# A change to a kernel

A Trainium2 kernel in raw Bass. Each change is traced through the code before it is run; then its result is given, and at the end why.

## The inputs

The reference program's inputs, by name, type and shape:

~~~text
L0_attn_a_x: float32 [4, 512, 128]
L0_attn_a_W1: float32 [128, 256]
L0_attn_a_b1: float32 [256]
L0_attn_a_W2: float32 [128, 256]
L0_attn_a_b2: float32 [256]
L0_attn_a_conv_w: float32 [256, 4]
L0_attn_a_conv_b: float32 [256]
L0_attn_a_A_log: float32 [256, 16]
L0_attn_a_x_proj_w: float32 [256, 96]
L0_attn_a_dt_proj_w: float32 [64, 256]
L0_attn_a_dt_proj_b: float32 [256]
L0_attn_a_D_skip: float32 [256]
L0_attn_a_Wo: float32 [256, 128]
L0_attn_a_bo: float32 [128]
L0_attn_b_Wqkv: float32 [384, 128]
L0_attn_b_bqkv: float32 [384]
L0_attn_b_Wd: float32 [128, 128]
L0_attn_b_bd: float32 [128]
L0_ffn_ln1_g: float32 [128]
L0_ffn_ln1_b: float32 [128]
L0_ffn_ln2_g: float32 [128]
L0_ffn_ln2_b: float32 [128]
L0_ffn_wq: float32 [128, 128]
L0_ffn_bq: float32 [128]
L0_ffn_wk: float32 [128, 128]
L0_ffn_bk: float32 [128]
L0_ffn_wv: float32 [128, 128]
L0_ffn_bv: float32 [128]
L0_ffn_wo: float32 [128, 128]
L0_ffn_bo: float32 [128]
L0_ffn_gate_w: float32 [128, 8]
L0_ffn_gate_b: float32 [8]
L0_ffn_w1: float32 [8, 128, 512]
L0_ffn_b1: float32 [8, 512]
L0_ffn_w2: float32 [8, 512, 128]
L0_ffn_b2: float32 [8, 128]
~~~

## The kernel

This version passes the check below. Parts that the changes do not touch are left out, as marked.

~~~python
from contextlib import ExitStack, contextmanager
from itertools import zip_longest
import numpy as np
import concourse.bass as bass
import concourse.mybir as mybir
F32 = mybir.dt.float32
U32 = mybir.dt.uint32
BF16 = mybir.dt.bfloat16
ALU = mybir.AluOpType
ACT = mybir.ActivationFunctionType
AX = mybir.AxisListType
P = 128
B, S, H = 4, 512, 128
T = B * S
TPB = S // P
TILES = T // P
# ... lines 17 to 19 left out
NH, HD = 16, 8
# ... lines 21 to 105 left out
def vec(core, name, k=0, n=1):
# ... lines 107 to 113 left out
def load_phase(core, nc):
    loaded = core.sem("x_and_weights_loaded")
    core.regions_blank = core.sem("regions_blank")
# ... lines 117 to 139 left out
def mamba_phase(core, nc):
    sem, x_sb = core.sem, core.x
    core.regions_blank = nc.alloc_semaphore("regions_blank")
    with ExitStack() as ctx:
# ... lines 144 to 201 left out
        s = {n: sem("m_" + n) for n in names.split()}
        x_in = [sem("m_x_in%d" % b) for b in range(B)]
        rows_out = [sem("m_rows_out%d" % b) for b in range(B)]
        ring_in = [sem("m_ring_in%d" % i) for i in range(RING)]
# ... lines 206 to 223 left out
        with nc.Block() as block:
# ... lines 225 to 270 left out
            def _(pool):
# ... lines 272 to 274 left out
                for b in range(B):
                    tiles = slice(b * TPB, (b + 1) * TPB)
                    pool.wait_ge(s["ln_done"], b + 1)
                    nc.gpsimd.tensor_tensor(x_sb[:, tiles, :], x_sb[:, tiles, :],
                                            row(core, "m_bo").unsqueeze(1).to_broadcast([P, TPB, H]),
                                            ALU.add).then_inc(s["bias_out"], 1)
# ... lines 281 to 315 left out
            def _(act):
# ... lines 317 to 356 left out
                def steps(b):
# ... lines 358 to 362 left out
                    last.then_inc(s["z_out"], 1)
                def decline(b):
                    act.wait_ge(s["z_out"], b + 1)
# ... lines 366 to 426 left out
            def _(dve):
# ... lines 428 to 537 left out
                def add_output(b):
                    tiles = slice(b * TPB, (b + 1) * TPB)
                    dve.wait_ge(s["o_ps"], b + 1)
                    dve.wait_ge(s["bias_out"], b + 1)
# ... lines 542 to 583 left out
            def _(pe):
# ... lines 585 to 622 left out
                def project_dt(b):
                    pe.wait_ge(s["xp_sb"], b + 1)
                    if b >= 1:
                        pe.wait_ge(s["z_out"], b)
# ... lines 627 to 655 left out
                def skip_term(b):
                    if b == 0:
                        pe.wait_ge(s["diag_out"], 1)
                        pe.wait_ge(s["z_out"], B)
# ... lines 660 to 729 left out
PARTS = 3
QK_ROWS = PARTS * PARTS * HD
SHIFT_ROWS = QK_ROWS + PARTS
SHIFT_AT = 96
HEAD_COLS = 32
GROUP = P // HEAD_COLS
GROUPS = NH // GROUP
# ... lines 737 to 746 left out
def query_rows(scr):
    return scr.rearrange("i d h s -> (i d) h s").unsqueeze(1).to_broadcast([PARTS * HD, PARTS, scr.shape[2], S]).rearrange(
        "r j h s -> r j (h s)")
def query_columns(scr):
    return scr.rearrange("i d h s -> (i d) h s")
def key_rows(scr):
    return scr.rearrange("d j h s -> (d j) h s")
def rows_of_part(i):
    return slice(i * PARTS * HD, (i + 1) * PARTS * HD)
UNITS = NH * TPB
LAG = 32
QUARTERS = 4
EARLY = ((B - 1) * S - (E - 1) * P) // P
LATE = SLOTS - EARLY
IN_QUARTER = UNITS // QUARTERS
# ... lines 762 to 764 left out
STEPS = GROUPS * TPB
SCORE_BANKS = 3
MAX_BANKS = 3
STAGES = 3
V_COLS = HD + 1
V_ROW = NH * V_COLS + HEAD_COLS - V_COLS + 1
# ... lines 771 to 777 stand in the diff
        ps = ctx.enter_context(nc.psum_tensor(tag + "ps", [P, 8, 512], F32))
        MAXQ, SCORE, O_BANK, SIDE = (0, 1, 2), (3, 4, 5), 6, 7
        XT_BANK, UP_BANK, DOWN_BANK = (0, 1), (2, 3), (4, 5)
        stats = sb("stats", [P, TPB, 6])
# ... lines 782 to 785 left out
        xh = sb("xh", [P, TILES, H])
# ... lines 787 to 790 left out
        operands = sb("operands", [P, 2 * NH * S])
        ops = operands[:, :].bitcast(BF16).rearrange("p (o i h s) -> p o i h s", o=2, i=2, h=NH)
        v_op = sb("v_op", [P, 3, TPB, V_ROW])
        row_min = sb("row_min", [P, 2, NH, TPB])
        min_part = sb("min_part", [P, PARTS, IN_QUARTER], BF16)
        min_rest = sb("min_rest", [P, IN_QUARTER])
        max_part = sb("max_part", [PARTS * IN_QUARTER, QUARTERS, P], BF16)
        e_sb = sb("e", [P, 3, GROUP, S])
        o_raw = sb("o_raw", [P, S])
        z_inv = sb("z_inv", [P, TPB, GROUP])
# ... lines 801 to 806 left out
        h2n = sb("h2n", [P, TILES, ROW_COLS])
# ... lines 808 to 816 left out
        place_u = sb("place_u", [P, TILES], U32)
        count = sb("count", [P, E])
        tiles_of = sb("tiles_of", [P, E, TILES])
# ... lines 820 to 834 left out
        def reuse(n):
            late[0] += n
            return operands[:, late[0] - n:late[0]]
# ... lines 838 to 845 left out
        y_tok = reuse(TILES * H).rearrange("p (t c) -> p t c", t=TILES)
# ... lines 847 to 850 left out
        names = ("route_early rows_early_out owner_early_out scattered_first passed wall_in ones_in v_set ids_in n_stats n_mv n_var n_rstd xh_out xb_out hn_out hT_ps hT_sb qk_ps qk_sb "
                 "split v_ps v_sb parts_stored max_ps max_out m_split mT_ps m_out "
                 "s_ps e_out pv_ps o_raw_out oT_ps z_out o_out on_ps on_sb wo_ps x2_out xr_out l_stats l_mv l_var l_rstd "
                 "l_out h2_ps h2_sb lg_ps lg_out top_out tie_out rank_out pick_out hot_out hotb_out count_ps base_set "
                 "base_out sum_out picked_out placed_out place_out scattered route owner_out rows_out "
# ... lines 856 to 862 stand in the diff
        def stored(b):
            return b if b else B
        def q_op(b, rows):
            return ops[rows, b % 2, 0]
        def k_op(b, rows):
# ... lines 868 to 872 left out
        def tiles(b):
            return slice(b * TPB, (b + 1) * TPB)
        def by_tile(t):
            return t.rearrange("p (t c) -> p t c", t=TPB)
        def quarter_heads(k):
            return slice(k * GROUP, (k + 1) * GROUP)
# ... lines 879 to 882 left out
        def side_use(kind, b, k=0):
            side_uses.append((kind, b, k))
# ... lines 885 to 916 left out
        def side_left(kind, b, k):
            return {"normed": (s["hT_sb"], b + 1), "project": (s["qk_sb"], 2 * (b - 1) + k + 1), "values": (s["v_sb"], b + 1),
                    "maxima": (s["m_out"], QUARTERS * b + k + 1), "group": (s["o_out"], b * GROUPS + k + 1),
                    "attended": (s["on_sb"], b + 1), "output": (s["x2_out"], b + 1), "hidden": (s["h2_sb"], b + 1),
                    "logits": (s["lg_out"], b + 1), "ranks": (s["base_out"], b + 1)}[kind]
        def side_free(kind, b, k=0):
            i = side_uses.index((kind, b, k))
            return side_left(*side_uses[i - 1])
        QK = slice(0, QK_ROWS)
        QKS = slice(0, SHIFT_ROWS)
        with nc.Block() as block:
# ... lines 928 to 1005 left out
            def _(sp):
                def store_parts(b):
                    for j in range(PARTS):
                        sp.wait_ge(s["split"], (b - 1) * SPLIT_OPS + 2 * j + 1)
                        for i, scr in enumerate((q_scr[b, j], k_scr[b, :, j])):
                            sp.dma_start(scr.rearrange("d h s -> h d s"), part[:, i, j, :]).then_inc(s["parts_stored"], 16)
                    sp.wait_ge(s["parts_stored"], 16 * 2 * PARTS * b)
                def load_group(b, g):
                    if b >= 2:
                        sp.wait_ge(s["s_ps"], (b - 2) * UNITS + (g + 1) * GROUP * TPB)
                    heads = slice(g * GROUP, (g + 1) * GROUP)
                    sp.dma_start(q_op(b, slice(0, QK_ROWS))[:, heads, :], query_rows(q_scr[stored(b), :, :, heads, :])).then_inc(
                        op_in[b % 2][g], 16)
                    for i in range(PARTS):
                        sp.dma_start(k_op(b, rows_of_part(i))[:, heads, :], key_rows(k_scr[stored(b), :, :, heads, :])).then_inc(
# ... lines 1021 to 1030 stand in the diff
                for g in range(GROUPS):
                    load_group(0, g)
                for o in range(2):
                    sp.dma_start(k_op(o, slice(QK_ROWS, SHIFT_ROWS)),
                                 core.dram["ones"].rearrange("j (h s) -> j h s", h=NH)).then_inc(s["ones_in"], 16)
                for b in range(B):
                    shifts(b, 0)
                    shifts(b, 1)
                    if b + 1 < B:
                        store_parts(b + 1)
                        for g in range(GROUPS // 2):
                            load_group(b + 1, g)
                    shifts(b, 2)
                    if b + 1 < B:
                        for g in range(GROUPS // 2, GROUPS):
# ... lines 1046 to 1072 left out
            def _(act):
# ... lines 1074 to 1089 left out
                def exponential(b, u):
                    q, hh = u // GROUP, u % GROUP
# ... lines 1092 to 1094 left out
                    act.wait_ge(s["s_ps"], b * UNITS + u + 1)
                    nc.scalar.activation(e_sb[:, n % 3, hh, :], ps[:, SCORE[(b * UNITS + u) % SCORE_BANKS], :], ACT.Exp,
                                         scale=SCALE).then_inc(s["e_out"], 1)
# ... lines 1098 to 1104 stand in the diff
                    if b * GROUPS + g >= 1:
                        act.wait_ge(s["oT_ps"], b * GROUPS + g)
                    nc.scalar.copy(o_raw[:, :], ps[:, O_BANK, :]).then_inc(s["o_raw_out"], 1)
# ... lines 1108 to 1132 left out
                for i in range((B + 2) * UNITS):
# ... lines 1134 to 1142 left out
                    if 1 <= b <= B and u == 3:
                        leave(b - 1, GROUPS - 1)
# ... lines 1145 to 1182 left out
            def _(dve):
# ... lines 1184 to 1203 left out
                def shift_split(b, k):
                    done = SPLIT_OPS * (QUARTERS * b + k)
                    minus = row_min[:, b % 2, quarter_heads(k), :].rearrange("p h t -> p (h t)")
                    dve.wait_ge(s["max_out"], b * UNITS + (k + 1) * IN_QUARTER)
                    if done:
                        dve.wait_ge(s["mT_ps"], QUARTERS * b + k)
                    nc.vector.tensor_copy(min_part[:, 0, :], minus).then_inc(s["m_split"], 1)
                    dve.wait_ge(s["m_split"], done + 1)
                    nc.vector.tensor_tensor(min_rest[:, :], minus, min_part[:, 0, :], ALU.subtract).then_inc(s["m_split"], 1)
                    dve.wait_ge(s["m_split"], done + 2)
                    nc.vector.tensor_copy(min_part[:, 1, :], min_rest[:, :]).then_inc(s["m_split"], 1)
                    dve.wait_ge(s["m_split"], done + 3)
                    nc.vector.tensor_tensor(min_rest[:, :], min_rest[:, :], min_part[:, 1, :], ALU.subtract).then_inc(s["m_split"], 1)
                    dve.wait_ge(s["m_split"], done + 4)
                    nc.vector.tensor_copy(min_part[:, 2, :], min_rest[:, :]).then_inc(s["m_split"], 1)
                def o_of():
                    return ps[:, SIDE, :].rearrange("p (t h c) -> p t h c", t=TPB, c=HEAD_COLS)
                def divisors(b, g):
                    dve.wait_ge(s["oT_ps"], b * GROUPS + g + 1)
                    nc.vector.reciprocal(z_inv[:, :, :], o_of()[:, :, :, HD]).then_inc(s["z_out"], 1)
                def divided(b, g):
                    dve.wait_ge(s["z_out"], b * GROUPS + g + 1)
# ... lines 1226 to 1462 left out
            def _(pe):
# ... lines 1464 to 1484 left out
                def for_maximum(b, u):
                    hd, t, n = u // TPB, u % TPB, b * UNITS + u
                    if u % (GROUP * TPB) == 0:
                        pe.wait_ge(op_in[b % 2][hd // GROUP], 16 * (1 + PARTS) * (b // 2 + 1))
                    if n >= MAX_BANKS:
                        pe.wait_ge(s["max_out"], n - MAX_BANKS + 1)
                    nc.tensor.matmul(ps[:, MAXQ[n % MAX_BANKS], :], q_op(b, QK)[:, hd, t * P:(t + 1) * P],
                                     k_op(b, QK)[:, hd, :], start=True, stop=True).then_inc(s["max_ps"], 1)
                def turn_maxima(b, k):
                    pe.wait_ge(s["m_split"], SPLIT_OPS * (QUARTERS * b + k + 1))
# ... lines 1495 to 1497 left out
                def score(b, u):
# ... lines 1499 to 1502 left out
                    if u % IN_QUARTER == 0:
                        pe.wait_ge(m_in[u // IN_QUARTER], 16 * (b + 1))
# ... lines 1505 to 1507 left out
                    nc.tensor.matmul(ps[:, SCORE[n % SCORE_BANKS], :], k_op(b, QKS)[:, hd, t * P:(t + 1) * P],
                                     q_op(b, QKS)[:, hd, :], start=True, stop=True).then_inc(s["s_ps"], 1)
                def weighted(b, q):
                    g, t, n = q // TPB, q % TPB, b * STEPS + q
                    pe.wait_ge(s["e_out"], (n + 1) * GROUP)
                    if q == 0:
                        pe.wait_ge(s["v_sb"], b + 1)
                    if t == 0 and b * GROUPS + g >= 1:
                        pe.wait_ge(s["o_raw_out"], b * GROUPS + g)
# ... lines 1517 to 1521 left out
                def turn_group(b, g):
                    pe.wait_ge(s["o_raw_out"], b * GROUPS + g + 1)
                    pe.wait_ge(*side_free("group", b, g))
                    turn(SIDE, lambda t: o_raw[:, t * P:(t + 1) * P], s["oT_ps"])
                def turn_out(b):
                    pe.wait_ge(s["o_out"], (b + 1) * GROUPS)
# ... lines 1528 to 1652 left out
BLKS = P // BLK
TURNS = BLKS - 1
PADDED = GROUPS * (GROUP * HEAD_COLS + HD)
TURNED = GROUPS * (HEAD_COLS + HD)
# ... lines 1657 to 1664 left out
MT_HOOKS = (9, 10, 11, 12)
CASTS_AT = {3: ((0, 0),), 4: ((0, 1),), 5: ((1, 0),), 6: ((1, 1),), 7: ((2, 0),), 8: ((2, 1),)}
RESTS_AT = {4: ((0, 0),), 5: ((0, 1),), 6: ((1, 0),), 7: ((1, 1),)}
# ... lines 1668 to 1674 stand in the diff
            return ctx.enter_context(nc.sbuf_tensor("d_" + name, shape, dt))
        ps = ctx.enter_context(nc.psum_tensor("d_ps", [P, 8, 512], F32))
        STEP, TURN, TO_ACT, TO_DVE = (0, 1), 2, (3, 4), (5, 6, 7)
# ... lines 1678 to 1687 left out
        q_op = sb("q_op", [P, NH, S], BF16)
        k_op = sb("k_op", [P, NH, S], BF16)
        shift_rows = slice(SHIFT_AT, SHIFT_AT + PARTS)
# ... lines 1691 to 1695 left out
        max_part = sb("max_part", [PARTS * NH, P], BF16)
# ... lines 1697 to 1703 left out
        z_spread = sb("z_spread", [P, BLKS, NH])
# ... lines 1705 to 1711 left out
        mT = sb("mT", [P, 2, GROUPS, MT_COLS])
        g_pad = sb("g_pad", [P, PADDED])
        a_hop = sb("a_hop", [P, TURNED])
        a_all = sb("a_all", [P, TPB - 1, PADDED])
# ... lines 1716 to 1722 stand in the diff
        TILES_N = B * TPB
        OFF_GROUPS = [0, NH // 4, NH // 2, NH]
        DIAG_GROUPS = NH // 4
        GROUPS_OF = [DIAG_GROUPS + n for n in OFF_GROUPS]
# ... lines 1727 to 1732 left out
        def shift_in(n):
            return s["m_in_odd" if n % 2 else "m_in_even"]
        def later_tiles(n):
            b, t = bt(n)
            return b * (TPB - 1) + t
        def rows_of(t):
# ... lines 1739 to 1746 stand in the diff
        def by_group(t):
            return t.rearrange("p (g q) d -> p g q d", g=GROUPS)
        def step_bank(n):
            return ps[:, STEP[n % 2], 0:P]
        def turned_cols():
            return ps[:, TURN, 0:P].rearrange("p (q g d) -> p g q d", q=GROUP, g=GROUPS)
        def hop_span(k):
            r = (k - 1) // 2
            return slice(r * SPAN, (r + 1) * SPAN)
# ... lines 1756 to 1760 left out
        def heads_at_once(n):
            return max(1, GROUP // (n % TPB + 1)) if n % TPB < 2 else 1
# ... lines 1763 to 1823 left out
            return next((m for m in (n + 2, n + 3) if in_program(m) and place(m) == (n, h)), None)
        def later_tile_at(place, n, h):
            m = tile_at(place, n, h)
            return m if m is not None and m % TPB else None
# ... lines 1828 to 1834 stand in the diff
            b = goes_on(n, lead)
            return b if b != B else None
        act_place, dve_place = {}, {}
        def act_use(kind, n, i=0):
            act_place[kind, n, i] = len(act_place)
        def dve_use(kind, n, i=0):
            dve_place[kind, n, i] = len(dve_place)
        for n in range(-LEAD, TILES_N):
            if n >= 1:
                dve_use("output", n - 1)
            for h in range(HOOKS):
# ... lines 1846 to 1857 left out
                for i in scores_in(n, h):
                    act_use("score", n + 3, i)
# ... lines 1860 to 1868 left out
        def in_act(kind, n, i=0):
            return act_place[kind, n, i] + 1
        def in_dve(kind, n, i=0):
            return dve_place[kind, n, i] + 1
        def act_bank(kind, n, i=0):
            return ps[:, TO_ACT[act_place[kind, n, i] % 2], :]
        def dve_bank(kind, n, i=0):
            return ps[:, TO_DVE[dve_place[kind, n, i] % 3], :]
        def all_scores(n):
            return in_act("score", n, GROUPS_OF[n % TPB] - 1)
        def own_block_scores(n):
            return in_act("score", n, DIAG_GROUPS - 1)
        def all_mt(n):
            return in_act("mt", n, len(MT_HOOKS) - 1)
# ... lines 1883 to 1886 left out
        with nc.Block() as block:
            @block.gpsimd
            def _(pool):
# ... lines 1890 to 1893 left out
                def output_bias(b):
                    tiles = slice(b * TPB, (b + 1) * TPB)
                    pool.wait_ge(s["ln_done"], b + 1)
                    nc.gpsimd.tensor_tensor(x_sb[:, tiles, :], x_sb[:, tiles, :],
                                            row(core, "d_bd").unsqueeze(1).to_broadcast([P, TPB, H]),
                                            ALU.add).then_inc(s["bias_out"], 1)
                def inverse_block(n):
                    done = BLK_STEPS * n
                    pool.wait_ge(s["dve_out"], in_dve("sums_by_block", n))
                    pool.wait_ge(s["e_in"], 16 * (n + 1))
# ... lines 1904 to 1939 left out
            def _(sp):
                def store_parts(b):
                    for j in range(PARTS):
                        for i, scr in enumerate((q_scr[b, j], k_scr[b, :, j])):
                            sp.wait_ge(split_of(i), b * SPLIT_OPS + 2 * j + 1)
                            sp.dma_start(scr.rearrange("d h s -> h d s"), part[:, i, j, :]).then_inc(s["parts_stored"], 16)
                def first_queries():
                    sp.wait_ge(s["parts_stored"], 16 * 2 * PARTS)
                    sp.wait_ge(s["pad_in"], 32)
                    for piece, cols in enumerate(FIRST_COLS[:2]):
# ... lines 1950 to 1971 stand in the diff
                        own = slice(k * BLK, (k + 1) * BLK)
                        sp.dma_start(e_scr[n, k].rearrange("h i j -> i h j"), e_nat[own, n % 3, :, own]).then_inc(s["e_stored"], 16)
                    sp.wait_ge(s["e_stored"], 16 * BLKS * (n + 1))
                    if n >= 1:
                        sp.wait_ge(s["blk_step"], BLK_STEPS * (n - 1) + 1)
                    sp.dma_start(e_blk[:, :, :], e_scr[n].rearrange("k h i j -> (k h) i j")).then_inc(s["e_in"], 16)
                def inverses(n):
# ... lines 1979 to 1981 left out
                    if n >= 2:
                        sp.wait_ge(s["at_ps"], (HOPS + 1) * (n - 2) + 1)
                        sp.wait_ge(s["act_ps"], all_mt(n - 2))
                    for k in range(BLKS):
                        own = slice(k * BLK, (k + 1) * BLK)
                        sp.dma_start(xT[own, n % 2, :, own], x_scr[n, k].rearrange("h c i -> c h i")).then_inc(s["x_in"], 16)
                for i, op in enumerate((q_op, k_op)):
                    sp.dma_start(op[P // 2:P, :, :], core.dram["pad"][i].rearrange("j (h s) -> j h s", h=NH)).then_inc(
                        s["pad_in"], 16)
                for n in range(-LEAD, TILES_N):
# ... lines 1992 to 1994 left out
                        inverses(n + 1)
                    if in_program(n + 3) and (n + 3) % TPB != 0:
                        blocks_out(n + 3)
# ... lines 1998 to 2004 stand in the diff
                        store_parts(goes_on(n, 4))
                    if n == -4:
                        first_queries()
# ... lines 2008 to 2011 left out
            def _(act):
                def turned_in(b):
                    act.wait_ge(s["act_ps"], in_act("hT", b))
# ... lines 2015 to 2021 left out
                def biased(b, i):
                    act.wait_ge(s["act_ps"], in_act("qk", b, i))
# ... lines 2024 to 2028 left out
                def split_cast(b, j, i):
                    done = b * SPLIT_OPS
                    if j == 0:
                        if b < B:
                            act.wait_ge(s["rot3"], 2 * b + i + 1)
                        else:
                            act.wait_ge(s["act_out"], in_act("qk", b, i))
# ... lines 2036 to 2039 left out
                def first_keys():
                    act.wait_ge(s["parts_stored"], 16 * 2 * PARTS)
                    act.wait_ge(s["pad_in"], 32)
                    for piece, cols in enumerate(FIRST_COLS):
                        for i in range(PARTS):
                            act.dma_start(k_op[rows_of_part(i), :, cols], key_rows(k_scr[0, :, :, :, cols])).then_inc(
                                s[f"first_in{piece}"], 16)
                        if piece == 2:
                            for i in range(PARTS):
                                act.dma_start(q_op[i:QK_ROWS:PARTS, :, cols], query_columns(q_scr[0, :, :, :, cols])).then_inc(
                                    s[f"first_in{piece}"], 16)
                def own_exponential(n):
                    act.wait_ge(s["diff_out"], n + 1)
                    if n >= 4:
                        act.wait_ge(s["z_out"], n - 3)
                    nc.scalar.activation(eii[:, n % 4, :], diff[:, :], ACT.Exp, scale=SCALE).then_inc(s["eii_out"], 1)
                def exponential(n, i):
                    b, t = bt(n)
                    if i == 0 and n >= 3:
                        act.wait_ge(s["act_ps"], all_mt(n - 3))
                    if i == DIAG_GROUPS and b >= 1:
                        act.wait_ge(s["g_ps"], later_tiles(n - TPB))
                    act.wait_ge(s["act_ps"], in_act("score", n, i))
                    bank = act_bank("score", n, i)
                    if i < DIAG_GROUPS:
                        nc.scalar.activation(e_nat[:, n % 3, i * GROUP:(i + 1) * GROUP, :].rearrange("p h j -> p (h j)"), bank,
                                             ACT.Exp, scale=SCALE).then_inc(s["act_out"], 1)
                    else:
                        heads = NH // OFF_GROUPS[t]
                        g = i - DIAG_GROUPS
                        nc.scalar.activation(e_off[t][:, g * heads:(g + 1) * heads, :, :].rearrange("p h j i -> p (h j i)"),
                                             bank[:, 0:heads * t * P], ACT.Exp, scale=SCALE).then_inc(s["act_out"], 1)
                def multiplied(n, i):
                    act.wait_ge(s["act_ps"], in_act("mt", n, i))
# ... lines 2074 to 2076 left out
                def sums_leave(n):
                    act.wait_ge(s["act_ps"], in_act("sums", n))
                    if later_tiles(n) >= 2:
                        act.wait_ge(s["dve_ps"], in_dve("turned_sums", previous_later(n)))
                    nc.scalar.copy(z_off[:, :], act_bank("sums", n)[:, 0:P]).then_inc(s["act_out"], 1)
# ... lines 2082 to 2088 stand in the diff
                    if m is not None:
                        own_exponential(m)
                        shifts_leave(m)
# ... lines 2092 to 2130 left out
            def _(dve):
# ... lines 2132 to 2170 left out
                def swapped(b, i):
                    dve.wait_ge(s["act_out"], in_act("qk", b, i))
# ... lines 2173 to 2195 left out
                def maximum(n, g):
                    heads, cols = heads_at_once(n), (n % TPB + 1) * P
# ... lines 2198 to 2201 left out
                def own_difference(n):
                    b, t = bt(n)
                    dve.wait_ge(s["dve_out"], max(all_maxima(n), in_dve("own", b)))
                    if n >= 1:
                        dve.wait_ge(s["eii_out"], n)
                    nc.vector.tensor_tensor(diff[:, :], sii[:, b % 2, t, :], row_min[:, n % 2, :], ALU.add).then_inc(s["diff_out"], 1)
                def shift_split(n):
                    done = SPLIT_OPS * n
                    minus = row_min[:, n % 2, :]
                    if n >= 1:
                        dve.wait_ge(s["act_ps"], in_act("shifts", n - 1))
                    nc.vector.tensor_copy(min_part[:, 0, :], minus).then_inc(s["m_split"], 1)
                    dve.wait_ge(s["m_split"], done + 1)
                    nc.vector.tensor_tensor(min_rest[:, :], minus, min_part[:, 0, :], ALU.subtract).then_inc(s["m_split"], 1)
                    dve.wait_ge(s["m_split"], done + 2)
                    nc.vector.tensor_copy(min_part[:, 1, :], min_rest[:, :]).then_inc(s["m_split"], 1)
                    dve.wait_ge(s["m_split"], done + 3)
                    nc.vector.tensor_tensor(min_rest[:, :], min_rest[:, :], min_part[:, 1, :], ALU.subtract).then_inc(s["m_split"], 1)
                    dve.wait_ge(s["m_split"], done + 4)
                    nc.vector.tensor_copy(min_part[:, 2, :], min_rest[:, :]).then_inc(s["m_split"], 1)
                def own_values(n):
                    b, t = bt(n)
                    dve.wait_ge(s["eii_out"], n + 1)
                    dve.wait_ge(s["dve_out"], in_dve("values", b))
                    nc.vector.tensor_tensor(vn[:, n % 4, :, :], v_raw[:, b % 3, t, :, :],
                                            eii[:, n % 4, :].unsqueeze(2).to_broadcast([P, NH, HD]), ALU.mult).then_inc(s["vn_out"], 1)
                def block_sums(n, g):
                    dve.wait_ge(s["act_out"], own_block_scores(n))
                    heads = slice(g * GROUP, (g + 1) * GROUP)
                    nc.vector.tensor_reduce(z_col[:, n % 2, heads], e_nat[:, n % 3, heads, :], AX.X, ALU.add).then_inc(s["sums_out"], 1)
                def own_sum(n):
                    dve.wait_ge(s["sums_out"], GROUPS * (n + 1))
                    dve.wait_ge(s["eii_out"], n + 1)
                    nc.vector.tensor_tensor(z_col[:, n % 2, :], z_col[:, n % 2, :], eii[:, n % 4, :], ALU.add).then_inc(s["z_out"], 1)
                def off_sum(n):
                    dve.wait_ge(s["z_out"], n + 1)
# ... lines 2238 to 2242 left out
                def spread_sums(n):
                    if n % TPB:
                        dve.wait_ge(s["dve_out"], in_dve("turned_sums", n))
                    else:
                        dve.wait_ge(s["z_out"], n + 1)
                    if n >= 1:
                        dve.wait_ge(s["dve_ps"], in_dve("sums_by_block", n - 1))
                    nc.vector.tensor_tensor(z_spread[:, :, :], z_col[:, n % 2, :].unsqueeze(1).to_broadcast([P, BLKS, NH]),
                                            w["blocks"].rearrange("p (k h) -> p k h", k=BLKS), ALU.mult).then_inc(s["z_spread"], 1)
# ... lines 2252 to 2256 left out
                def add_output(n):
                    dve.wait_ge(s["dve_ps"], in_dve("output", n))
                    dve.wait_ge(s["bias_out"], n // TPB + 1)
# ... lines 2260 to 2324 left out
                def right_side(n):
                    dve.wait_ge(s["vn_out"], n + 1)
# ... lines 2327 to 2334 left out
                def turned_hop(n, k):
                    dve.wait_ge(s["at_ps"], (HOPS + 1) * n + k)
                    nc.vector.transpose(a_hop[:, :].rearrange("p (g c) -> p g c", g=GROUPS)[:, :, 0:HD],
# ... lines 2338 to 2353 left out
            def _(pe):
                def act_free(kind, n, i=0):
                    if act_place[kind, n, i] >= 2:
                        pe.wait_ge(s["act_out"], act_place[kind, n, i] - 1)
                    return act_bank(kind, n, i)
                def dve_free(kind, n, i=0):
                    if dve_place[kind, n, i] >= 3:
                        pe.wait_ge(s["dve_out"], dve_place[kind, n, i] - 2)
                    return dve_bank(kind, n, i)
                def turn_in(b):
                    pe.wait_ge(s["ln_done"], b + 1)
                    bank = act_free("hT", b)
                    for t in range(TPB):
                        last = nc.tensor.transpose(bank[:, rows_of(t)], xh[:, t, :], core.ident[:, :])
                    last.then_inc(s["act_ps"], 1)
                def project_values(b):
                    pe.wait_ge(s["act_out"], in_act("hT", b))
                    bank = dve_free("values", b)
                    for t in range(TPB):
                        last = nc.tensor.matmul(bank[:, rows_of(t)], hT[:, rows_of(t)], w["d_wqkv"][:, 2 * H:3 * H],
                                                start=True, stop=True)
                    last.then_inc(s["dve_ps"], 1)
                def project(b, i):
                    pe.wait_ge(s["act_out"], in_act("hT", b))
                    weights = w["d_wqkv"][:, i * H:(i + 1) * H] if b < B else w[("f_wq", "f_wk")[i]]
                    nc.tensor.matmul(act_free("qk", b, i), weights, hT, start=True, stop=True).then_inc(s["act_ps"], 1)
                def own_scores(b):
                    pe.wait_ge(s["prod_out"], b + 1)
                    bank = dve_free("own", b)
                    for t in range(TPB):
                        last = nc.tensor.matmul(bank[:, t * NH:(t + 1) * NH], swap[:, 0, rows_of(t)], w["head_sum"],
                                                start=True, stop=True)
                    last.then_inc(s["dve_ps"], 1)
                def for_maximum(n, g):
                    b, t = bt(n)
                    heads, cols = heads_at_once(n), (t + 1) * P
                    if n == 0 and g == 0:
# ... lines 2391 to 2398 stand in the diff
                        nc.tensor.matmul(bank[:, hh * cols:(hh + 1) * cols], q_op[0:SHIFT_AT, hd, rows_of(t)],
                                         k_op[0:SHIFT_AT, hd, 0:cols], start=(hh == 0), stop=False)
                    own = bank[:, 0:heads * cols].rearrange("p (h c) -> p h c", h=heads)[:, :, rows_of(t)]
                    nc.tensor.matmul(own, w["ident_b"], w["mask_up"].unsqueeze(1).to_broadcast([P, heads, P]),
                                     start=False, stop=True).then_inc(s["dve_ps"], 1)
                def turn_shifts(n):
                    pe.wait_ge(s["m_split"], SPLIT_OPS * (n + 1))
                    nc.tensor.matmul(act_free("shifts", n)[0:PARTS * NH, 0:P], min_part[:, :, :].rearrange("p j h -> p (j h)"),
                                     w["ident_b"], start=True, stop=True).then_inc(s["act_ps"], 1)
                def score(n, i):
                    b, t = bt(n)
                    if i == 0:
                        pe.wait_ge(shift_in(n), 16 * (n // 2 + 1))
                    bank = act_free("score", n, i)
                    own = rows_of(t)
                    if i < DIAG_GROUPS:
                        nc.tensor.matmul(bank, w["ident_b"], w["mask_diag4"], start=True, stop=False)
                        for hh in range(GROUP):
                            hd = i * GROUP + hh
                            last = nc.tensor.matmul(bank[:, hh * P:(hh + 1) * P], q_op[:, hd, own], k_op[:, hd, own],
                                                    start=False, stop=(hh == GROUP - 1))
                    else:
                        heads = NH // OFF_GROUPS[t]
                        g = i - DIAG_GROUPS
                        for hh in range(heads):
                            hd = g * heads + hh
                            for j in range(t):
                                c = (hh * t + j) * P
                                last = nc.tensor.matmul(bank[:, c:c + P], k_op[:, hd, rows_of(j)], q_op[:, hd, own],
                                                        start=True, stop=True)
                    last.then_inc(s["act_ps"], 1)
                def sums(n):
# ... lines 2431 to 2433 left out
                    for g in range(GROUPS):
                        for j in range(t):
                            for hh in range(GROUP):
                                last = nc.tensor.matmul(bank[hh * HEAD_COLS:(hh + 1) * HEAD_COLS, 0:P], w["ones_at"][:, g, :],
                                                        e_off[t][:, g * GROUP + hh, j, :], start=(g == 0 and j == 0),
                                                        stop=(g == GROUPS - 1 and j == t - 1))
                    last.then_inc(s["act_ps"], 1)
                def turn_sums(n):
                    pe.wait_ge(s["act_out"], in_act("sums", n))
                    nc.tensor.transpose(dve_free("turned_sums", n)[:, 0:P], z_off[:, :], core.ident[:, :]).then_inc(
                        s["dve_ps"], 1)
                def sums_by_block(n):
                    pe.wait_ge(s["z_spread"], n + 1)
                    nc.tensor.matmul(dve_free("sums_by_block", n)[:, 0:BLK], z_spread[:, :, :].rearrange("p k h -> p (k h)"),
                                     w["in_block"], start=True, stop=True).then_inc(s["dve_ps"], 1)
                def multiplied(n, i):
# ... lines 2450 to 2452 left out
                    for r in range(SPANS):
                        first = r * SPAN
                        for q in range(GROUP):
                            hd = i * GROUP + q
# ... lines 2457 to 2459 left out
                    last.then_inc(s["act_ps"], 1)
# ... lines 2461 to 2529 left out
                def hop(n, k):
# ... lines 2531 to 2535 left out
                    for g in range(GROUPS):
                        for q in range(GROUP):
                            own = slice(q * SPAN, q * SPAN + rows)
                            last = nc.tensor.matmul(
# ... lines 2540 to 2542 left out
                                start=False, stop=(g == GROUPS - 1), skip_group_check=True)
# ... lines 2544 to 2566 left out
def store_phase(core, nc):
    stored = core.sem("stored")
# ... lines 2569 to 2574 left out
def semaphores_of_phase(core, nc):
# ... lines 2576 to 2579 left out
    core.sem = allocate
    yield
    core.sem = nc.alloc_semaphore
    nc.clear_and_free_semaphores(handles)
    nc.all_engine_barrier()
def build(nc, arrays, layers=(0, 1, 2, 3)):
    core = Core()
    with ExitStack() as ctx:
        core.sem = nc.alloc_semaphore
        core.dram = {}
        for name, a in arrays.items():
            core.dram[name] = nc.dram_tensor(name, a.shape, mybir.dt.from_np(a.dtype), kind="ExternalInput").ap()
        core.out = nc.dram_tensor("out_0", [B, S, H], F32, kind="ExternalOutput").ap()
        def keep(name, shape, dt=F32):
            return ctx.enter_context(nc.sbuf_tensor(name, shape, dt))
        core.x = keep("x", [P, TILES, H])[:, :, :]
        core.minus_half = keep("minus_half", [P, 2 * TPB])[:, :]
        core.w = {}
        mamba_weights = ExitStack()
        later = ("in_L0_attn_a_x", "ones", "pad", "f_wall", "blank", "m_taps")
        for name, a in sorted(arrays.items(), key=lambda item: item[0].startswith("m_")):
            if name not in later:
                core.w[name] = (mamba_weights if name.startswith("m_") else ctx).enter_context(nc.sbuf_tensor("sb_" + name, list(a.shape), mybir.dt.from_np(a.dtype)))[
                    tuple(slice(None) for _ in a.shape)]
        core.vec, core.rows, core.ident = core.w["vec"], core.w["rows"], core.w["ident"]
        core.q_scr = nc.dram_tensor("q_scr", [B + 1, PARTS, HD, NH, S], BF16, kind="Internal").ap()
        core.k_scr = nc.dram_tensor("k_scr", [B + 1, HD, PARTS, NH, S], BF16, kind="Internal").ap()
# ... lines 2607 to 2614 stand in the diff
        if 0 not in layers:
            load_phase(core, nc)
        if 0 in layers:
# ... lines 2618 to 2639 left out
~~~

## The check

Each version is built for the chip and then run in the instruction-level simulator with its race detector on. The run must end, and the outputs must be finite and agree with the reference within bounds. A version can fail by a data race, a semaphore race, a deadlock, NaN or inf, wrong values, a read of memory that it has not written, or a refusal by the build. The simulator fills memory that was never written with NaN and refuses most reads of bytes that still belong to an earlier tile.

## Change 1, to the kernel above

~~~diff
--- before.py
+++ after.py
@@ -771,7 +771,7 @@
 def ffn_phase(core, nc, tag, stores=False):
     x_sb, w = core.x, core.w
     rows_scr, y_scr = core.rows_scr[tag], core.y_scr
-    q_scr, k_scr, m_scr = core.q_scr, core.k_scr, core.m_scr
+    q_scr, k_scr = core.q_scr, core.k_scr
     with ExitStack() as ctx:
         def sb(name, shape, dt=F32):
             return ctx.enter_context(nc.sbuf_tensor(tag + name, shape, dt))
@@ -856,7 +856,6 @@
                  "xsT_ps xsT_sb up_ps midT_out stage_out down_ps y_out y_scattered x_out x_stored")
         s = {n: core.sem(tag + n) for n in names.split()}
         op_in = [[core.sem(f"{tag}op_in_{o}_{g}") for g in range(GROUPS)] for o in range(2)]
-        m_stored = [core.sem(f"{tag}m_stored_{k}") for k in range(QUARTERS)]
         m_in = [core.sem(f"{tag}m_in_{k}") for k in range(QUARTERS)]
         xs_in = [core.sem(f"{tag}xs_in_{j}") for j in range(SLOTS)]
         y_in = [core.sem(f"{tag}y_in_{b}") for b in range(B)]
@@ -1021,10 +1020,8 @@
                             op_in[b % 2][g], 16)
                 def shifts(b, k):
                     sp.wait_ge(s["m_out"], QUARTERS * b + k + 1)
-                    sp.dma_start(m_scr[b, k].rearrange("j r s -> (j r) s"), max_part[:, k, :]).then_inc(m_stored[k], 16)
-                    sp.wait_ge(m_stored[k], 16 * (b + 1))
-                    sp.dma_start(q_op(b, slice(QK_ROWS, SHIFT_ROWS))[:, quarter_heads(k), :],
-                                 m_scr[b, k].rearrange("j (h t) s -> j h (t s)", t=TPB)).then_inc(m_in[k], 16)
+                    sp.dma_start(q_op(b, slice(QK_ROWS, SHIFT_ROWS))[:, quarter_heads(k), :].rearrange("j h (t s) -> j (h t) s", t=TPB),
+                                 max_part[:, k, :]).then_inc(m_in[k], 16)
                 def load_walls(first):
                     for e in range(first, first + E // 4):
                         sp.dma_start(wall[:, e, :], core.dram["f_wall"][:, e, :]).then_inc(s["wall_in"], 16)
@@ -1098,7 +1095,7 @@
                 def shifts_leave(b, k):
                     act.wait_ge(s["mT_ps"], QUARTERS * b + k + 1)
                     if b >= 1:
-                        act.wait_ge(m_stored[k], 16 * b)
+                        act.wait_ge(m_in[k], 16 * b)
                     nc.scalar.copy(max_part[:, k, :], ps[0:PARTS * IN_QUARTER, SIDE, 0:P]).then_inc(s["m_out"], 1)
                 def leave(b, g):
                     act.wait_ge(s["pv_ps"], b * STEPS + (g + 1) * TPB)
@@ -1668,7 +1665,7 @@
 FIRST_COLS = (slice(0, P), slice(P, 2 * P), slice(2 * P, S))
 def delta_phase(core, nc):
     x_sb, w = core.x, core.w
-    q_scr, k_scr, m_scr = core.q_scr, core.k_scr, core.md_scr
+    q_scr, k_scr = core.q_scr, core.k_scr
     e_scr, x_scr = core.e_scr, core.x_scr
     with ExitStack() as ctx:
         def sb(name, shape, dt=F32):
@@ -1716,7 +1713,7 @@
         gT = sb("gT", [P, P])
         aT = sb("aT", [P, 2, P])
         names = ("set zero_set pad_in ln_stats ln_mv ln_var ln_rstd ln_done swapped rot1 rot2 rot3 prod_out split_q split_k parts_stored "
-                 "first_in0 first_in1 first_in2 op_in0 op_in1 bias_out m_split diff_out eii_out vn_out m_stored m_in_even m_in_odd sums_out z_out z_spread e_stored e_in "
+                 "first_in0 first_in1 first_in2 op_in0 op_in1 op_in2 op_in3 bias_out m_split diff_out eii_out vn_out m_in_even m_in_odd sums_out z_out z_spread e_stored e_in "
                  "blk_step x_stored x_in g_ps gT_sb gn_ps gn_sb at_ps hop_in at_sb an_ps an_sb "
                  "act_ps act_out dve_ps dve_out").split()
         s = {n: core.sem("d_" + n) for n in names}
@@ -1739,8 +1736,6 @@
             return slice(t * P, (t + 1) * P)
         def of_head(t, hd):
             return t[:, hd * HEAD_COLS:(hd + 1) * HEAD_COLS]
-        def heads_of(half):
-            return slice(half * NH // 2, (half + 1) * NH // 2)
         def own_cols(t):
             return t.rearrange("p (g c) -> p g c", g=GROUPS)[:, :, 0:P].rearrange(
                 "p g (q c) -> p g q c", q=GROUP)[:, :, :, 0:HD]
@@ -1828,7 +1823,7 @@
         def begins_early(n):
             return in_program(n) and n % TPB >= 2
         def ahead(b):
-            return (0, 2)[b] if b < 2 else TPB
+            return (0, 1, 3, 4, 4)[b]
         def goes_on(n, lead):
             return next((b for b in range(B + 1) if TPB * b - lead - ahead(b) == n), None)
         def starts_in(n, lead):
@@ -1950,22 +1945,19 @@
                         for i in range(PARTS):
                             sp.dma_start(q_op[i:QK_ROWS:PARTS, :, cols], query_columns(q_scr[0, :, :, :, cols])).then_inc(
                                 s[f"first_in{piece}"], 16)
-                def operands(b):
+                def operands(b, g):
                     sp.wait_ge(s["parts_stored"], 16 * 2 * PARTS * (b + 1))
-                    for half in range(2):
-                        sp.wait_ge(s["act_ps"], in_act("score", b * TPB - 1, DIAG_GROUPS + (half + 1) * NH // 2 - 1))
-                        heads = heads_of(half)
-                        sp.dma_start(q_op[0:QK_ROWS, heads, :], query_rows(q_scr[b, :, :, heads, :])).then_inc(
-                            s[f"op_in{half}"], 16)
-                        for i in range(PARTS):
-                            sp.dma_start(k_op[rows_of_part(i), heads, :], key_rows(k_scr[b, :, :, heads, :])).then_inc(
-                                s[f"op_in{half}"], 16)
+                    sp.wait_ge(s["act_ps"], in_act("score", b * TPB - 1, DIAG_GROUPS + (g + 1) * GROUP - 1))
+                    heads = slice(g * GROUP, (g + 1) * GROUP)
+                    sp.dma_start(q_op[0:QK_ROWS, heads, :], query_rows(q_scr[b, :, :, heads, :])).then_inc(
+                        s[f"op_in{g}"], 16)
+                    for i in range(PARTS):
+                        sp.dma_start(k_op[rows_of_part(i), heads, :], key_rows(k_scr[b, :, :, heads, :])).then_inc(
+                            s[f"op_in{g}"], 16)
                 def shifts(n):
                     t = n % TPB
                     sp.wait_ge(s["act_out"], in_act("shifts", n))
-                    sp.dma_start(m_scr[n].rearrange("j h s -> (j h) s"), max_part[:, :]).then_inc(s["m_stored"], 16)
-                    sp.wait_ge(s["m_stored"], 16 * (n + 1))
-                    sp.dma_start(q_op[shift_rows, :, rows_of(t)], m_scr[n]).then_inc(shift_in(n), 16)
+                    sp.dma_start(q_op[shift_rows, :, rows_of(t)], max_part[:, :]).then_inc(shift_in(n), 16)
                 def blocks_out(n):
                     sp.wait_ge(s["act_out"], own_block_scores(n))
                     for k in range(BLKS):
@@ -1998,7 +1990,8 @@
                     if in_program(n + 3) and (n + 3) % TPB == 0:
                         shifts(n + 3)
                     if in_program(n + 4) and n >= 0 and n % TPB == 0:
-                        operands((n + 4) // TPB)
+                        for g in range(GROUPS):
+                            operands((n + 4) // TPB, g)
                     if in_program(n + 4) and (n + 4) % TPB != 0:
                         shifts(n + 4)
                     if goes_on(n, 4) is not None:
@@ -2082,7 +2075,7 @@
                 def shifts_leave(n):
                     act.wait_ge(s["act_ps"], in_act("shifts", n))
                     if n >= 1:
-                        act.wait_ge(s["m_stored"], 16 * n)
+                        act.wait_ge(shift_in(n - 1), 16 * ((n - 1) // 2 + 1))
                     nc.scalar.copy(max_part[:, :], act_bank("shifts", n)[0:PARTS * NH, 0:P]).then_inc(s["act_out"], 1)
                 def beside(n, h):
                     m = maxima_done(n, h - 1)
@@ -2391,8 +2384,8 @@
                         pe.wait_ge(s["pad_in"], 32)
                     if n < len(FIRST_COLS) and g == 0:
                         pe.wait_ge(s[f"first_in{n}"], 16 * 2 * PARTS)
-                    if n >= TPB and t == 0 and g * heads in (0, NH // 2):
-                        pe.wait_ge(s[f"op_in{2 * g * heads // NH}"], 16 * (1 + PARTS) * b)
+                    if n >= TPB and t == 0:
+                        pe.wait_ge(s[f"op_in{g}"], 16 * (1 + PARTS) * b)
                     bank = dve_free("maximum", n, g)
                     for hh in range(heads):
                         hd = g * heads + hh
@@ -2607,8 +2600,6 @@
         core.rows_scr = {tag: nc.dram_tensor(tag + "rows_scr", [REGION_ROWS, ROW_COLS], F32, kind="Internal").ap()
                          for tag in ("f1_", "f3_")}
         core.y_scr = nc.dram_tensor("y_scr", [T + REGION_ROWS, H], F32, kind="Internal").ap()
-        core.m_scr = nc.dram_tensor("m_scr", [B, QUARTERS, PARTS, IN_QUARTER, P], BF16, kind="Internal").ap()
-        core.md_scr = nc.dram_tensor("md_scr", [TILES, PARTS, NH, P], BF16, kind="Internal").ap()
         core.e_scr = nc.dram_tensor("e_scr", [TILES, BLKS, NH, BLK, BLK], F32, kind="Internal").ap()
         core.x_scr = nc.dram_tensor("x_scr", [TILES, BLKS, NH, BLK, BLK], F32, kind="Internal").ap()
         core.bc_scr = nc.dram_tensor("bc_scr", [B, 2 * N_STATE, S], F32, kind="Internal").ap()
~~~

### Trace

1. The hunks, in order.
 - `ffn_phase` drops `m_scr` and the four `m_stored` semaphores.
 - `shifts(b, k)` becomes one SP DMA, `max_part[:, k, :]` to the shift rows of `q_op(b)`, on `m_in[k]`.
 - `shifts_leave(b, k)` waits `m_in[k]` instead of `m_stored[k]`.
 - `delta_phase` drops `m_scr` and `m_stored`, adds `op_in2` and `op_in3`, and drops `heads_of`.
 - `ahead(b)` goes from (0, 2, 4, 4, 4) to (0, 1, 3, 4, 4).
 - `operands` is cut from two halves into four groups.
 - Delta's `shifts(n)` becomes one DMA, and its `shifts_leave` waits `shift_in(n - 1)`.
 - `for_maximum` waits `op_in{g}`.
 - `build` drops two DRAM tensors.

2. Shapes of the ffn DMA. `UNITS` = 16·4 = 64 and `IN_QUARTER` = 16, so the source is [48, 128] BF16. `QK_ROWS` = 72 and `SHIFT_ROWS` = 75, so the destination is [3, 4, 512], viewed as [3, 16, 128]. Element counts are 6144 on each side. The head stride is 512 and the tile stride 128, so `(h t)` merges into one step of 128. The old route wrote rows as `(j r)` and read r back as `(h t)`, so source row j·16 + h·4 + t lands at the same place as before.

3. Is this operand legal, with 48 partitions against 3? The Trainium skill's DMA page says that an SBUF pattern takes its partition from dim 0 only. The source steps one row in dim 0. The destination steps one row in dim 0 over 3 partitions, and its later dims stay inside the row. Differing ranks already occur: `store_parts` pairs a [16, 8, 512] DRAM view with a [128, 512] SBUF source. Neither side transposes, casts or touches PSUM, so SP may issue it. Whether the builder splits the 48 source rows into j and r internally is not printed.

4. Does ACT overwrite `max_part[:, k, :]` while the DMA reads it? `act.wait_ge(m_in[k], 16 * b)` at b = 1 needs 16, the full count of the b = 0 DMA; at b = 3 it needs 48. Each k has its own semaphore, and the DMA for b follows ACT's copy for b, which follows that wait. Two DMAs never share the count, so it closes.

5. Does the DMA overwrite shift rows that PE still reads? For b = 2, `load_group(2, g)` on SP waits `s_ps` at (g + 1)·16 for every g, up to 64, before `shifts(2, 0)` is reached. All scores of batch 0 have then completed. Batch 1 uses the other half of `ops`. PE reads after `m_in` reaches 16·(b + 1), which now means the one DMA has landed.

6. Could ACT and SP wait on each other in ffn? ACT at b needs only the DMA of b - 1, issued at the SP position where the removed store stood, with `m_out` as its only wait. No cycle appears.

7. Delta's `shifts(n)`. The source is [48, 128] with rows (j h), from `min_part` as "p j h"; the destination `q_op[96:99, :, rows_of(t)]` is [3, 16, 128]. The order matches `m_scr[n]` as "(j h) s".

8. Delta's alternating semaphores. At n = 1 ACT waits `m_in_even` ≥ 16; at n = 2, `m_in_odd` ≥ 16; at n = 3, `m_in_even` ≥ 32; at n = 15, n - 1 = 14 gives `m_in_even` ≥ 128. DMAs 0, 2, …, 14 make 8·16 = 128. Can DMA n + 2 fill the count for n? It needs `shifts_leave(n + 2)`, which comes after `shifts_leave(n + 1)` has waited for DMA n. It cannot.

9. `operands(b, g)` against scores. For tile 4b - 1, t = 3, `OFF_GROUPS[3]` = 16, one head per off group. The waits are on score indices 7, 11, 15 and 19, which are heads 3, 7, 11 and 15; diagonal scores are 0 to 3 and come earlier. So the heads being overwritten have had their last reads by scores. Maximum matmuls of that tile precede its shifts and therefore its scores. The tile 4b - 1 scores still running read other heads.

10. Counts for `op_in`. Each call adds 4·16 = 64 to `op_in{g}`, so b = 1, 2, 3 give 64, 128, 192, equal to `16 * (1 + PARTS) * b`. At t = 0 `heads_at_once` is 4, so g runs 0 to 3 and each g matches four heads. Does a new wait close a cycle? Group 0 formerly needed score 11 and now needs 7. Group 1 still needs 11, group 2 needed 19 and now needs 15, and group 3 still needs 19. Every requirement is equal or weaker.

11. `ahead`. `store_parts(b)` on SP falls at n = 4b - 4 - ahead(b): -4, -1, 1, 4, 8 (formerly -4, -2, 0, 4, 8). `operands` comes at n = 0, 4, 8 for b = 1, 2, 3, and needs 192, 288, 384 of `parts_stored`. Stored by then are batches 0–1, 0–2 and 0–3, and the next store on SP stands after the wait. At n = 4, `operands(2)` precedes `store_parts(3)`; at n = 8, `operands(3)` precedes `store_parts(4)`. The totals are exact and no later DMA can fill them. Index 4 exists in the tuple for b = B.

12. Do batches now meet too closely? Starts shift to 0, 3, 5, 8, 12 against 0, 2, 4, 8, 12. Spacings are 3, 2, 3, 4; the smallest, 2, already occurred, so buffer reuse has no shorter gap than before. Batch 0 has lead 0 and the others at least 1, so `own` and `values` of batch 1 come no nearer to tile 4 than batch 0's do to tile 0. The places in `act_place` and `dve_place` come from the same `goes_on`. Exact hook orders are in omitted lines.

13. Does SP blocking at n = 1 hold back a producer of the splits? Before `store_parts(2)` it has issued `inverses(2)`, `shifts(4)` and `shifts(5)`, and the splits follow from projections that need none of SP's later items in the printed code. No cycle is found.

14. Other users of removed names. Every printed use of `m_scr`, `md_scr`, `m_stored` and `heads_of` is gone; omitted lines are not judged. Semaphores: four fewer in ffn, one more in delta, whose list has 51. No SBUF is added.

15. Weighing. The riskiest new access is delta's direct DMA out of the single `max_part`; `act.wait_ge(shift_in(n - 1), 16 * ((n - 1) // 2 + 1))` orders its overwrite. The residual risk is the changed `ahead` among unprinted hooks, with a deadlock as its likeliest form. The forecast is a pass.

Verdict before the run: it passes the check (chance of passing: 80 in 100).

### Result

The version passed the check. It also gave the right result on a Trainium2 chip.

## Why change 1 passed

A near version deadlocked:

~~~text
DeadlockException: Deadlock detected!
simulate(): machine quiescent with 7 timeline(s) still parked — deadlock:
  Core 0: SP waits for an instruction of its own.
  Core 0: SP is stuck at I-8246 (EventSemaphore, just before kernel.py:1952): d_parts_stored (Sem116) is 96 and must be >= 192. SP I-8270 (DMACopy, kernel.py:1940) would add 16, but comes 20 instructions after this wait, on the same engine; 23 more instructions would add to it.
  Core 0: DVE is stuck at I-9954 (TensorReduce, kernel.py:2192): d_dve_ps (Sem150) is 56 and must be >= 57. PE I-11942 (Matmult, kernel.py:2395) would add 1, but comes 5 instructions after I-11937, where PE is stuck; 171 more instructions would add to it.
[cut]
~~~

From that version to this one:

~~~diff
--- before.py
+++ after.py
@@ -1824,5 +1824,5 @@
             return in_program(n) and n % TPB >= 2
         def ahead(b):
-            return (0, 0, 2, 3, 4)[b]
+            return (0, 1, 3, 4, 4)[b]
         def goes_on(n, lead):
             return next((b for b in range(B + 1) if TPB * b - lead - ahead(b) == n), None)
~~~

The tightest place is SP's own order in delta. `operands(b, g)` first waits `16 * 2 * PARTS * (b + 1)`, which is 192 for b = 1, and the loop issues it at n = 0. In the same trip, `store_parts(goes_on(n, 4))` stands after it. Batch b is stored at n = 4b - 4 - ahead(b), so b = 1 to 3 need ahead(b) of at least 1.

`return (0, 1, 3, 4, 4)[b]` gives n = -1, 1 and 4, before the operand loads at 0, 4 and 8. The near version's `(0, 0, 2, 3, 4)` puts `store_parts(1)` at n = 0, behind the wait that needs it. The message shows this: `d_parts_stored` is 96, batch 0's six DMAs, the wait wants 192, and the DMA that would add 16 "comes 20 instructions after this wait, on the same engine". One DMA plus "23 more" makes 24, which is batches 1 to 4. DVE's stop follows from PE, likely parked on `op_in0`; the message excerpt does not name PE's wait. The rule comes from the code and the message: an engine cannot pass its own wait.

The direct shift DMAs hold too. ACT waits for the full 16 of the previous one before it rewrites `max_part`, and the Trainium skill's DMA page says only the full 16 means the data landed.

The trace in hindsight. Step 11 decided it: it placed the stores at -4, -1, 1, 4, 8 against operand loads at 0, 4, 8, and the near version fails at exactly that relation.

Step 12 is false in "buffer reuse has no shorter gap than before": starts 0, 3, 5, 8, 12 give 3 between batches 2 and 3, where 0, 2, 4, 8, 12 gave 4. The smallest gap, 2, is the same in both.

Step 12 rested on left-out hooks, and step 13 on partly left-out SP lines. Step 3 took the shape of `part` from left-out lines. The run settles that the builder accepts the 48-row source against 3 partitions and that no hook deadlocks; the chip's right result is a separate run.

To carry over. When a schedule offset moves a DMA store, compute for every batch whether the store still precedes, on the same engine's queue, the wait that counts it; a tie within one loop trip is settled by the order of the calls.
